# A change to a kernel

A Trainium2 kernel in raw Bass. Each change is traced through the code before it is run; then its result is given, and at the end why.

## The inputs

From the reference program:

~~~python
kernel_name = 'mk_vit_tower_cls_d1_tok_img512_r4_aca6d5'
~~~

The reference program's inputs, by name, type and shape:

~~~text
x: float32 [128, 3, 224, 224]
cls_tok: float32 [1, 1, 128]
L0_tok_conv_w: float32 [768, 128]
L0_tok_conv_b: float32 [128]
L0_tok_cls_token: float32 [1, 1, 128]
L0_tok_pos_embed: float32 [1, 197, 128]
L0_tok_ln1_w: float32 [4, 128]
L0_tok_ln1_b: float32 [4, 128]
L0_tok_qkv_w: float32 [4, 128, 384]
L0_tok_qkv_b: float32 [4, 384]
L0_tok_proj_w: float32 [4, 128, 128]
L0_tok_proj_b: float32 [4, 128]
L0_tok_ln2_w: float32 [4, 128]
L0_tok_ln2_b: float32 [4, 128]
L0_tok_fc1_w: float32 [4, 128, 256]
L0_tok_fc1_b: float32 [4, 256]
L0_tok_fc2_w: float32 [4, 256, 128]
L0_tok_fc2_b: float32 [4, 128]
L0_tok_norm_w: float32 [128]
L0_tok_norm_b: float32 [128]
L0_attn_Wx: float32 [512, 128]
L0_attn_bx: float32 [512]
L0_attn_Wfx: float32 [512, 128]
L0_attn_bfx: float32 [512]
L0_attn_Wslice: float32 [32, 64]
L0_attn_bslice: float32 [32]
L0_attn_Wq: float32 [64, 64]
L0_attn_Wk: float32 [64, 64]
L0_attn_Wv: float32 [64, 64]
L0_attn_Wout: float32 [128, 512]
L0_attn_bout: float32 [128]
L0_attn_temperature: float32 [1, 8, 1, 1]
L0_ffn_Wg: float32 [128, 16]
L0_ffn_bg: float32 [16]
L0_ffn_We: float32 [16, 128, 128]
L0_ffn_be: float32 [16, 128]
~~~

## The kernel

This version passes the check below. Parts that the changes do not touch are left out, as marked.

~~~python
import concourse.bass as bass
from concourse import mybir
from contextlib import ExitStack
def vit_slice_moe(nc, D, out):
    f32 = mybir.dt.float32
    f32r = mybir.dt.float32r
    i32 = mybir.dt.int32
    ALU = mybir.AluOpType
    ACT = mybir.ActivationFunctionType
    AX = mybir.AxisListType
    ds = bass.ds
    IMGS, _, KCH, NPATCH = D["patches"].shape
    LAYERS = D["qkv_w"].shape[0]
    DIM = 128
    HEADS = 8
    HD = DIM // HEADS
    TT = 99
# ... lines 18 to 21 left out
    NPAIR = IMGS // 2
# ... lines 23 to 25 left out
    SCALE = float(HD) ** -0.5
    NBUF = 4
    START = 24
    ctx = ExitStack()
    with ctx:
# ... lines 31 to 34 left out
        H = sb("H", [TT, 2 * IMGS, DIM])
# ... lines 36 to 39 left out
        mv = sb("mv", [TT, 2, 4, 2])
        ve = sb("ve", [TT, 2, 4])
        rstd = sb("rstd", [TT, 2, 4])
# ... lines 43 to 82 left out
        SH, SM, SD = 8, 32, 64
        SL = SH * SM
        wnorm = sb("wnorm", [TT, 2, DIM])
        bnorm = sb("bnorm", [TT, 2, DIM])
# ... lines 87 to 102 left out
        x1e = sb("x1e", [TT, 2, 4, DIM + 1])
# ... lines 104 to 129 left out
        onec = sb("onec", [TT, 1])
        mvall = sb("mvall", [TT, 2 * IMGS])
        rall = sb("rall", [TT, 2 * IMGS])
# ... lines 133 to 152 left out
        ps = ctx.enter_context(nc.psum_tensor("ps", [128, 8, 512], f32))
# ... lines 154 to 165 left out
        def counter(name):
            counters.append(sem(name))
            return counters[-1]
# ... lines 169 to 218 left out
        fin_stats = counter("fin_stats")
        fin_meanvar = counter("fin_meanvar")
        fin_var_eps = counter("fin_var_eps")
        fin_rstd = counter("fin_rstd")
        fin_normed = counter("fin_normed")
        fin_weighted = counter("fin_weighted")
        fin_done = counter("fin_done")
# ... lines 226 to 243 left out
        sl_mean = counter("sl_mean")
        sl_meanT = counter("sl_meanT")
        sl_meanT_in = counter("sl_meanT_in")
        sl_weightsT = counter("sl_weightsT")
        sl_weightsT_in = counter("sl_weightsT_in")
        sl_tokens = counter("sl_tokens")
        sl_tokens_in = counter("sl_tokens_in")
        sl_tokensT = counter("sl_tokensT")
        sl_tokensT_in = counter("sl_tokensT_in")
        sl_keys = counter("sl_keys")
        sl_keys_in = counter("sl_keys_in")
        sl_values = counter("sl_values")
        sl_values_in = counter("sl_values_in")
        sl_scores = counter("sl_scores")
        sl_scores_masked = counter("sl_scores_masked")
        sl_score_max = counter("sl_score_max")
        sl_score_negmax = counter("sl_score_negmax")
        sl_probs = counter("sl_probs")
        sl_probsT = counter("sl_probsT")
        sl_probsT_in = counter("sl_probsT_in")
        sl_prob_sums_inverted = counter("sl_prob_sums_inverted")
        sl_mixed = counter("sl_mixed")
        sl_mixed_in = counter("sl_mixed_in")
        sl_out = counter("sl_out")
        sl_bias_in = counter("sl_bias_in")
        sl_added = counter("sl_added")
        gate_stats = counter("gate_stats")
# ... lines 271 to 276 stand in the diff
        exp_normed = counter("exp_normed")
        exp_normedT = counter("exp_normedT")
        exp_normedT_in = counter("exp_normedT_in")
        exp_out = counter("exp_out")
        exp_added = counter("exp_added")
        w_in = sem("w_in")
        w_pe = sem("w_pe")
        w_dv = sem("w_dv")
        w_pl = sem("w_pl")
        g_pe = sem("g_pe")
        g_dv = sem("g_dv")
        g_act = sem("g_act")
        g_out = sem("g_out")
        g_in = sem("g_in")
        gb_in = [sem(f"gb_in{i}") for i in range(2)]
        o_out = [sem(f"o_out{i}") for i in range(2)]
        block = ctx.enter_context(nc.Block())
        def bank(i, rows, cols_):
            return ps[0:rows, i, 0:cols_]
        STEPS = HEADS
        ON_DVE = (1,)
        ON_ACT = tuple(s for s in range(STEPS) if s not in ON_DVE)
        def copied(q, s):
            mine, done = (ON_DVE, stack_by_dve) if s in ON_DVE else (ON_ACT, stack_by_act)
            return done, START + len(mine) * q + mine.index(s) + 1
        def last_read(q, s):
            return START + 16 * (q - 1) - (4 if s < 4 else 0)
        @block.sync
        def _(sp):
# ... lines 306 to 312 left out
            sp.dma_start(rowb[:, :], D["conv_b_row"].to_broadcast([TT, DIM])).then_inc(c_in, 16)
# ... lines 314 to 320 left out
            odd = H[:, :, :].rearrange("p (n two) d -> p n two d", two=2)
            sp.dma_start(odd[R_CLS:R_CLS + 1, :, 1, :], clsrow[:, 0:1, :].to_broadcast([1, IMGS, DIM])).then_inc(c_rows, 16)
            sp.dma_start(odd[R_OUT:R_OUT + 1, :, 1, :], D["cls_tok"].unsqueeze(1).to_broadcast([1, IMGS, DIM])).then_inc(c_rows, 16)
            with sp.Fori(1, IMGS // NBUF) as it:
                for b in range(NBUF):
                    sp.wait_ge(emb_done, it * NBUF + (b - NBUF + 1))
                    sp.dma_start(U[:, b * KCH * NPATCH:(b + 1) * KCH * NPATCH],
                                 D["patches"][ds(it * NBUF + b, 1)].rearrange("a p c t -> (a p) (c t)")).then_inc(p_in[b], 16)
            with sp.Fori(0, LAYERS) as L:
                lay = lambda name: D[name][ds(L, 1)].rearrange("a p n -> (a p) n")
# ... lines 331 to 333 left out
                sp.dma_start(bvrow[:, :], lay("bv_row").to_broadcast([TT, DIM])).then_inc(wa_in, 16)
                sp.dma_start(pbrow[:, :], lay("pb_row").to_broadcast([TT, DIM])).then_inc(wa_in, 16)
# ... lines 336 to 338 left out
                sp.dma_start(w2[:, :, :], D["fc2_w"][ds(L, 1)].rearrange("a (c p) n -> p (a c) n", p=128)).then_inc(wb_in, 16)
                sp.dma_start(fbrow[:, :], lay("fb_row").to_broadcast([TT, DIM])).then_inc(wb_in, 16)
            sp.wait_ge(tower_added, START + 1 + LAYERS * NPAIR)
            loads = [
                (wnorm[:, 0, :], D["norm_w_row"].to_broadcast([TT, DIM])),
                (wnorm[0:R_OUT, 1, :], D["norm_w_row"].to_broadcast([R_OUT, DIM])),
                (wnorm[R_OUT:TT, 1, :], D["zero_row"]),
                (bnorm[:, 0, :], D["norm_b_row"].to_broadcast([TT, DIM])),
                (bnorm[0:R_OUT, 1, :], D["norm_b_row"].to_broadcast([R_OUT, DIM])),
                (bnorm[R_OUT:TT, 1, :], D["cls_tok"]),
# ... lines 349 to 351 left out
                (bsl[:, :], D["bsl_row"].to_broadcast([TT, SM])),
                (rtemp[:, :], D["temp_row"].to_broadcast([128, SH])),
# ... lines 354 to 358 left out
                (borow[:, :], D["bo_row"].to_broadcast([TT, DIM])),
                (we[:, :, :], D["we"].rearrange("e d o -> d e o")),
                (wg[:, :], D["wg"]),
                (bg[:, :], D["bg_row"].to_broadcast([IMGS, NE])),
                (be[:, :], D["be"]),
                (iota[:, :], D["iota_row"].to_broadcast([IMGS, NE])),
# ... lines 365 to 372 left out
            sp.dma_start(gateb[:, :], gate_d.to_broadcast([TT, IMGS])).then_inc(g_in, 16)
            sp.dma_start(idxrow[:, :], idx_d).then_inc(g_in, 16)
            def load_gbe(p, b):
                sp.dma_start(GB[:, b, :, :], gbe_d[ds(p * 2, 2), :].unsqueeze(0).to_broadcast([TT, 2, DIM])).then_inc(gb_in[b], 16)
            sp.wait_ge(init_done, 1)
            def store(p, b):
                sp.wait_ge(exp_added, START + p + 1)
                ob = OB[:, b, :, :].rearrange("p (i two) d -> p i two d", two=2)
                dst = out[ds(p * 2, 2), :, :].rearrange("i t d -> t i d")
# ... lines 382 to 387 left out
            with sp.Fori(0, NPAIR // 2 - 1) as r:
# ... lines 389 to 398 left out
        def _(pool):
# ... lines 400 to 406 left out
            def inv_std(gp, b, s_ve, s_z, s_pw):
                pool.wait_ge(s_ve, START + gp + 1)
                pool.wait_ge(s_z, START + gp - 1)
                nc.gpsimd.tensor_tensor(rstd[:, b, :], ve[:, b, :], half[:, :], ALU.pow).then_inc(s_pw, 1)
            def add_row(gp, p, s_z, row, s_out):
                pool.wait_ge(init_done, 1)
                pool.wait_ge(s_z, START + gp + 1)
                nc.gpsimd.tensor_tensor(H[:, ds(p * 4, 4), :], H[:, ds(p * 4, 4), :],
                                        row[:, :].unsqueeze(1).to_broadcast([TT, 4, DIM]), ALU.add).then_inc(s_out, 1)
            def normed(gp, p, b):
                pool.wait_ge(att_normedT, START + gp)
                nc.gpsimd.tensor_tensor(z[:, :, :], H[:, ds(p * 4, 4), :], mv[:, b, :, 0:1].to_broadcast([TT, 4, DIM]),
                                        ALU.subtract).then_inc(att_centred, 1)
                pool.wait_ge(att_centred, START + gp + 1)
                pool.wait_ge(att_rstd, START + gp + 1)
                nc.gpsimd.tensor_tensor(z[:, :, :], z[:, :, :], rstd[:, b, :].unsqueeze(2).to_broadcast([TT, 4, DIM]),
                                        ALU.mult).then_inc(att_normed, 1)
            with pool.Fori(0, LAYERS) as L:
                g0 = L * NPAIR
                def bias(p):
                    add_row(g0 + p, p, att_normed, pbrow, att_bias_in)
                def pair(p, b):
                    pool.wait_ge(wa_in, 80 * L + 80)
                    inv_std(g0 + p, b, att_var_eps, att_normed, att_rstd)
                    normed(g0 + p, p, b)
                    bias(p)
                with pool.Fori(0, NPAIR // 2) as r:
                    for b in (0, 1):
                        pair(2 * r + b, b)
                pool.wait_ge(wb_in, 48 * L + 48)
                inv_std(g0, 0, mlp_var_eps, mlp_normed, mlp_rstd)
                with pool.Fori(0, NPAIR // 2 - 1) as r:
                    for b in (0, 1):
                        p = 2 * r + b
                        inv_std(g0 + p + 1, 1 - b, mlp_var_eps, mlp_normed, mlp_rstd)
                        add_row(g0 + p, p, mlp_normed, fbrow, mlp_bias_in)
                inv_std(g0 + NPAIR - 1, 1, mlp_var_eps, mlp_normed, mlp_rstd)
                for p in (NPAIR - 2, NPAIR - 1):
                    add_row(g0 + p, p, mlp_normed, fbrow, mlp_bias_in)
            pool.wait_ge(tower_added, START + 1 + LAYERS * NPAIR)
# ... lines 447 to 460 stand in the diff
                pool.wait_ge(sl_normed, START + f + 1)
                nc.gpsimd.tensor_tensor(H[:, ds(f * 4, 4), :], H[:, ds(f * 4, 4), :],
                                        borow[:, :].unsqueeze(1).to_broadcast([TT, 4, DIM]), ALU.add).then_inc(sl_bias_in, 1)
                pool.wait_ge(sl_max, START + f + 1)
                nc.gpsimd.tensor_tensor(lv, lv, gmx[:, :].unsqueeze(2).to_broadcast([TT, 4 * SH, SM]),
                                        ALU.subtract).then_inc(sl_shifted, 1)
                pool.wait_ge(sl_sum_inverted, START + f + 1)
                nc.gpsimd.tensor_tensor(lv, lv, grec[:, :].unsqueeze(2).to_broadcast([TT, 4 * SH, SM]),
                                        ALU.mult).then_inc(sl_weights, 1)
                if A:
                    inv_std(p + 4, b, sl_var_eps, sl_normed, sl_rstd)
            inv_std(0, 0, sl_var_eps, sl_normed, sl_rstd)
            inv_std(1, 1, sl_var_eps, sl_normed, sl_rstd)
            slice_step(-2, 0)
            slice_step(-1, 1)
            with pool.Fori(0, NPAIR // 2 - 2) as r:
                for b in (0, 1):
                    slice_step(2 * r + b, b)
            slice_step(NPAIR - 4, 0, A=False)
# ... lines 480 to 486 stand in the diff
                    pool.wait_ge(gb_in[b], 16 * r + 16)
                    pool.wait_ge(exp_normed, START + p + 1)
                    for i in range(2):
                        hh = H[:, ds(p * 4 + 2 * i, 2), :]
                        last = nc.gpsimd.tensor_tensor(hh, hh, GB[:, b, i:i + 1, :].to_broadcast([TT, 2, DIM]), ALU.add)
                    last.then_inc(exp_bias_in, 1)
        @block.vector
        def _(dve):
            dve.wait_ge(init_done, 1)
            dve.wait_ge(c_in, 160)
            nc.vector.tensor_copy(selq[:, :, :, :], U[:, 1024:2048].rearrange("p (a b c) -> p a b c", a=4, b=2)).then_inc(sel_cast, 1)
            nc.vector.tensor_copy(selk[:, :, :, :], U[:, 0:1024].rearrange("p (a b c) -> p a b c", a=4, b=2)).then_inc(sel_cast, 1)
            nc.vector.tensor_tensor(clsrow[:, 0, :], clsrow[:, 0, :], clsrow[:, 1, :], ALU.add).then_inc(add_ready, 1)
            nc.vector.tensor_tensor(addend[:, 0, :], addend[:, 0, :], rowb[:, :], ALU.add)
            nc.vector.tensor_tensor(addend[0:R_CLS, 1, :], addend[0:R_CLS, 1, :], rowb[0:R_CLS, :], ALU.add).then_inc(add_ready, 1)
            dve.wait_ge(add_ready, 2)
            with dve.Fori(0, IMGS // NBUF) as it:
                for b in range(NBUF):
                    dve.wait_ge(emb_done, it * NBUF + b + 1)
                    nc.vector.tensor_tensor(H[:, ds((it * NBUF + b) * 2, 1), :], ps[0:TT, b:b + 1, 0:DIM],
                                            addend[:, 0:1, :], ALU.add)
                    nc.vector.tensor_tensor(H[0:R_CLS, ds((it * NBUF + b) * 2 + 1, 1), :], ps[0:R_CLS, b:b + 1, DIM:2 * DIM],
                                            addend[0:R_CLS, 1:2, :], ALU.add).then_inc(embedded, 1)
            for e in range(2):
                for b in range(2):
                    nc.vector.tensor_copy(ks[96:128, b, e:HEADS:2, :],
                                          mcols[96:128, 2 + e:3 + e].unsqueeze(2).to_broadcast([32, HEADS // 2, W2]))
# ... lines 514 to 516 left out
            def stats(gp, p, b, s_bn, s_agg, s_ve, s_pw, s_z):
                dve.wait_ge(s_z, START + gp - 1)
                for t in range(4):
                    last = nc.vector.bn_stats(bnst[:, b, t, :], H[:, ds(p * 4 + t, 1), :].rearrange("p a d -> p (a d)"))
                last.then_inc(s_bn, 1)
                dve.wait_ge(s_bn, START + gp + 1)
                nc.vector.memset(spare2[:, :], 0.0)
                for t in range(4):
                    last = nc.vector.bn_aggr(mv[:, b, t, :], bnst[:, b, t, :])
                last.then_inc(s_agg, 1)
                dve.wait_ge(s_agg, START + gp + 1)
                dve.wait_ge(s_pw, START + gp - 1)
                nc.vector.tensor_scalar(ve[:, b, :], mv[:, b, :, 1], EPS, None, ALU.add).then_inc(s_ve, 1)
            def normalise(dst, p, b):
                for t in range(4):
                    last = nc.vector.tensor_scalar(dst[:, t, 0:DIM], H[:, ds(p * 4 + t, 1), :].rearrange("p a d -> p (a d)"),
                                                   mv[:, b, t, 0:1], rstd[:, b, t:t + 1], ALU.subtract, ALU.mult)
                return last
            def normed(gp, p, b, s_pw, s_z, s_tr):
                dve.wait_ge(s_pw, START + gp + 1)
                dve.wait_ge(s_tr, START + gp)
                normalise(z, p, b).then_inc(s_z, 1)
            def low_parts(gp, src, bias, hi, lo, s_hi, s_sel, s_lo, selcount):
                dve.wait_ge(s_hi, START + gp + 1)
                dve.wait_ge(s_sel, selcount)
                nc.vector.scalar_tensor_tensor(out=lo[:, :], in0=src, scalar=bias, in1=hi[:, :].bitcast(f32),
                                               op0=ALU.add, op1=ALU.subtract).then_inc(s_lo, 1)
            def prep(gp, p, b, slot):
                if slot == "stats":
                    stats(gp, p, b, att_stats, att_meanvar, att_var_eps, att_rstd, att_normed)
# ... lines 547 to 550 left out
                if isinstance(slot, int):
                    dve.wait_ge(stacked, START + STEPS * gp + slot + 1)
                    dve.wait_ge(scoresT_ready, last_read(gp, slot))
                    for e in range(2):
                        last = nc.vector.tensor_scalar(ks[0:96, b, slot - 1 + e, :], bank(P_BANK, 96, W2),
                                                       mcols[0:96, e:e + 1], None, ALU.mult)
                    last.then_inc(stack_by_dve, 1)
                if slot == "V":
                    dve.wait_ge(v_projected, START + gp + 1)
                    dve.wait_ge(values_summed, START + 8 * (gp - 1))
                    for t in range(4):
                        last = nc.vector.tensor_tensor(
                            Vx[:, b, t, :, 0:HD],
                            ps[0:TT, P_BANK + 1, t * DIM:(t + 1) * DIM].rearrange("p (h d) -> p h d", h=HEADS),
                            bvrow[:, :].rearrange("p (h d) -> p h d", h=HEADS), ALU.add)
                    last.then_inc(v_in, 1)
            def period(gp, p, b, jj, S, O, P, P2):
# ... lines 568 to 586 left out
                nx2(0, "stats")
                smx(2)
                nx(0, "qlo")
                if O:
# ... lines 591 to 595 left out
                    nc.vector.tensor_tensor(on[:, :, :].rearrange("p q (x e) -> p (q x) e", e=HD), src[:, :, 0:HD],
                                            rec[:, :].unsqueeze(2).to_broadcast([TT, 2 * HEADS, HD]),
                                            ALU.mult).then_inc(out_normed, 1)
# ... lines 599 to 602 left out
                if O:
# ... lines 604 to 606 left out
                    nc.vector.tensor_tensor(H[:, ds(tile0, 2), :], H[:, ds(tile0, 2), :],
                                            bank(R_BANK, TT, 2 * DIM).rearrange("p (a d) -> p a d", a=2),
                                            ALU.add).then_inc(att_added, 1)
# ... lines 610 to 612 left out
                if S:
# ... lines 614 to 617 left out
                    nc.vector.tensor_scalar(m2v[:, :, 0:4:2].bitcast(f32r), mxv, -1.0, None, ALU.mult).then_inc(negmax_high, 1)
                    dve.wait_ge(negmax_high, START + n + 1)
                    nc.vector.scalar_tensor_tensor(out=m2v[:, :, 1:4:2], in0=mxv, scalar=-1.0, in1=m2v[:, :, 0:4:2],
                                                   op0=ALU.mult, op1=ALU.subtract).then_inc(negmax_split, 1)
                nx(1, "V")
            with dve.Fori(0, LAYERS) as L:
# ... lines 624 to 627 left out
                for slot in ("stats", "qlo", "klo"):
                    prep(g0, 0, 0, slot)
                prep(g0 + 1, 1, 1, "stats")
# ... lines 631 to 634 left out
                with dve.Fori(0, NPAIR // 2 - 2) as r:
# ... lines 636 to 646 left out
                def resid(gp, p, b):
                    dve.wait_ge(mlp_out, START + gp + 1)
                    dve.wait_ge(mlp_bias_in, START + gp + 1)
                    nc.vector.tensor_tensor(H[:, ds(p * 4, 4), :], H[:, ds(p * 4, 4), :],
                                            bank(4 + b, TT, 512).rearrange("p (a d) -> p a d", a=4), ALU.add).then_inc(tower_added, 1)
                def step(p, b, more_stats=True, more_norm=True, back=True):
                    if more_stats:
                        stats(g0 + p + 3, p + 3, 1 - b, mlp_stats, mlp_meanvar, mlp_var_eps, mlp_rstd, mlp_normed)
                    if more_norm:
                        normed(g0 + p + 2, p + 2, b, mlp_rstd, mlp_normed, mlp_normedT)
                    if back:
                        resid(g0 + p - 1, p - 1, 1 - b)
                stats(g0, 0, 0, mlp_stats, mlp_meanvar, mlp_var_eps, mlp_rstd, mlp_normed)
                stats(g0 + 1, 1, 1, mlp_stats, mlp_meanvar, mlp_var_eps, mlp_rstd, mlp_normed)
                normed(g0, 0, 0, mlp_rstd, mlp_normed, mlp_normedT)
                stats(g0 + 2, 2, 0, mlp_stats, mlp_meanvar, mlp_var_eps, mlp_rstd, mlp_normed)
                normed(g0 + 1, 1, 1, mlp_rstd, mlp_normed, mlp_normedT)
                step(0, 0, back=False)
                with dve.Fori(0, NPAIR // 2 - 2) as r:
                    step(2 * r + 1, 1)
                    step(2 * r + 2, 0)
                for q in (NPAIR - 3, NPAIR - 2, NPAIR - 1):
                    step(q, q % 2, False, q < NPAIR - 2)
                resid(g0 + NPAIR - 1, NPAIR - 1, 1)
            dve.wait_ge(tower_added, START + 1 + LAYERS * NPAIR)
            dve.wait_ge(w_in, 16 * 22)
            dve.wait_ge(w_pl, 1)
# ... lines 674 to 695 stand in the diff
            dve.wait_ge(w_dv, 1)
            dve.wait_ge(w_pe, 1)
            nc.vector.tensor_tensor(wcomb[:, :].rearrange("p (h m) -> p h m", m=SM),
                                    bank(0, 128, SL).rearrange("p (h m) -> p h m", m=SM),
                                    rtemp[:, :].unsqueeze(2).to_broadcast([128, SH, SM]), ALU.mult)
            nc.vector.tensor_tensor(bcomb[:, :].rearrange("p (h m) -> p h m", m=SM),
                                    bank(1, TT, SL).rearrange("p (h m) -> p h m", m=SM),
                                    bsl[:, :].unsqueeze(1).to_broadcast([TT, SH, SM]), ALU.add)
            nc.vector.tensor_copy(mqk[:, :], bank(2, SD, SD))
            nc.vector.tensor_copy(wvo[:, 0:4, :], bank(3, SD, 512).rearrange("p (h n) -> p h n", n=DIM))
            nc.vector.tensor_copy(wvo[:, 4:8, :], bank(4, SD, 512).rearrange("p (h n) -> p h n", n=DIM)).then_inc(w_dv, 1)
            dve.wait_ge(w_dv, 2)
            nc.vector.tensor_tensor(bcomb[:, :].rearrange("p (h m) -> p h m", m=SM),
                                    bcomb[:, :].rearrange("p (h m) -> p h m", m=SM),
                                    rtemp[0:TT, :].unsqueeze(2).to_broadcast([TT, SH, SM]), ALU.mult).then_inc(w_dv, 1)
            dve.wait_ge(w_dv, 3)
            def heads_of(b):
                return Lw[:, b, :, :].rearrange("p t (h m) -> p (t h) m", m=SM)
            def first_a(p, b):
                stats(p, p, b, sl_stats, sl_meanvar, sl_var_eps, sl_rstd, sl_normed)
            def first_b(p, b):
                dve.wait_ge(sl_normedT, START + p - 1)
                dve.wait_ge(sl_sums, START + p - 1)
                norm_out(p, b, x1e[:, b], sl_rstd, sl_normed)
            def first_c(p, b):
                dve.wait_ge(sl_logits, START + p + 1)
                dve.wait_ge(sl_weightsT, START + p - 1)
                dve.wait_ge(sl_sums, START + p - 1)
                nc.vector.tensor_tensor(Lw[:, b, :, :], ps[0:TT, 1:3, :].rearrange("p b (t n) -> p (b t) n", n=SL),
                                        bcomb[:, :].unsqueeze(1).to_broadcast([TT, 4, SL]), ALU.add).then_inc(sl_logits_in, 1)
# ... lines 726 to 735 left out
            def second_a(p):
                dve.wait_ge(sl_sums, START + p + 1)
                tv = ps[:, 3:5, 0:2 * (DIM + 1)].rearrange("p b (c n) -> p b c n", n=DIM + 1)
                nc.vector.tensor_scalar(seps[:, :].rearrange("p (b c) -> p b c", b=2), tv[:, :, :, DIM], 1e-5, None,
                                        ALU.add).then_inc(sl_norm_eps, 1)
# ... lines 741 to 745 left out
                nc.vector.tensor_tensor(Tp[:, :, :].rearrange("p (b c) n -> p b c n", b=2), tv,
                                        srec[:, :].rearrange("p (b c) -> p b c", b=2).unsqueeze(3)
                                        .to_broadcast([128, 2, 2, DIM + 1]), ALU.mult).then_inc(sl_mean, 1)
            def second_b(p):
                dve.wait_ge(sl_tokens, START + p + 1)
                dve.wait_ge(sl_tokensT, START + p)
                for k in range(4):
                    last = nc.vector.scalar_tensor_tensor(out=tok[:, k, :], in0=bfx[:, k % 2, :], scalar=Tp[:, k, DIM:DIM + 1],
                                                          in1=ps[:, 4, k * SD:(k + 1) * SD], op0=ALU.mult, op1=ALU.add)
                last.then_inc(sl_tokens_in, 1)
            def second_c(p):
                dve.wait_ge(sl_scores, START + p + 1)
                dve.wait_ge(sl_probsT, START + p)
                nc.vector.tensor_tensor(Sm[:, :, :], bank(4, 128, 512).rearrange("p (k n) -> p k n", k=4),
                                        smask[:, :].unsqueeze(1).to_broadcast([128, 4, 128]), ALU.add).then_inc(sl_scores_masked, 1)
# ... lines 761 to 763 left out
                nc.vector.tensor_scalar(nmx[:, :], rmx[:, :], -(float(SD) ** -0.5), None, ALU.mult).then_inc(sl_score_negmax, 1)
# ... lines 765 to 767 left out
            def third_b(p):
# ... lines 769 to 771 left out
                nc.vector.tensor_tensor(Gs[:, :, :], bank(5, 128, 512).rearrange("p (k n) -> p k n", k=4),
                                        arec[:, :].unsqueeze(2).to_broadcast([128, 4, DIM]), ALU.mult).then_inc(sl_mixed_in, 1)
            def third_c(p):
                dve.wait_ge(sl_out, START + p + 1)
                dve.wait_ge(sl_bias_in, START + p + 1)
                nc.vector.tensor_tensor(H[:, ds(p * 4, 4), :], H[:, ds(p * 4, 4), :],
                                        bank(5, TT, 512).rearrange("p (a d) -> p a d", a=4), ALU.add).then_inc(sl_added, 1)
# ... lines 779 to 784 left out
                    first_max(p + 2, b)
                if T:
                    third_a(p)
                    third_b(p)
                if S:
                    second_b(p + 1)
                if Z:
                    first_b(p + 3, 1 - b)
                if F:
                    first_d(p + 2, b)
                if T:
                    third_c(p)
                if A:
                    first_a(p + 4, b)
                if S:
                    second_c(p + 1)
            first_a(0, 0)
            first_b(0, 0)
            first_a(1, 1)
            slice_step(-2, 0, T=False, S=False)
            slice_step(-1, 1, T=False)
            with dve.Fori(0, NPAIR // 2 - 2) as r:
                for b in (0, 1):
                    slice_step(2 * r + b, b)
            slice_step(NPAIR - 4, 0, A=False)
            slice_step(NPAIR - 3, 1, Z=False, A=False)
# ... lines 811 to 830 stand in the diff
            nc.vector.tensor_tensor(lg[:, :], bank(1, IMGS, NE), bg[:, :], ALU.add).then_inc(g_dv, 1)
            dve.wait_ge(g_dv, 2)
            nc.vector.max(top[:, :], lg[:, :]).then_inc(g_dv, 1)
            dve.wait_ge(g_dv, 3)
            nc.vector.max_index(topi[:, :], top[:, :], lg[:, :])
            nc.vector.tensor_scalar(ntop[:, :], top[:, 0:1], -1.0, None, ALU.mult).then_inc(g_dv, 1)
            dve.wait_ge(g_dv, 4)
            nc.vector.tensor_copy(topf[:, :], topi[:, 0:1]).then_inc(g_dv, 1)
            dve.wait_ge(g_act, 1)
            nc.vector.reciprocal(gate[:, :], lsum[:, :]).then_inc(g_dv, 1)
            dve.wait_ge(g_dv, 6)
            nc.vector.tensor_scalar(onehot[:, :], iota[:, :], topf[:, :], gate[:, :], ALU.is_equal, ALU.mult).then_inc(g_dv, 1)
            dve.wait_ge(g_pe, 3)
            nc.vector.tensor_copy(onehotT[:, :], bank(2, NE, IMGS)).then_inc(g_dv, 1)
            dve.wait_ge(g_pe, 4)
            nc.vector.tensor_copy(gbe[:, :], bank(3, IMGS, DIM)).then_inc(g_dv, 1)
            dve.wait_ge(g_in, 32)
            def renorm(p):
                dve.wait_ge(exp_normedT, START + p)
                for t in range(4):
                    last = nc.vector.tensor_scalar(z[:, t, :], H[:, ds(p * 4 + t, 1), :].rearrange("p a d -> p (a d)"),
                                                   mvall[:, ds(p * 4 + t, 1)], rall[:, ds(p * 4 + t, 1)],
                                                   ALU.subtract, ALU.mult)
                last.then_inc(exp_normed, 1)
            def gated(p, b, r):
                dve.wait_ge(exp_out, START + p + 1)
                dve.wait_ge(exp_bias_in, START + p + 1)
                dve.wait_ge(o_out[b], START + 64 * r)
                for i in range(2):
                    last = nc.vector.scalar_tensor_tensor(
                        out=OB[:, b, 2 * i:2 * i + 2, :], in0=ps[0:TT, 2 + b, 2 * i * DIM:(2 * i + 2) * DIM].rearrange("p (t d) -> p t d", t=2),
                        scalar=gateb[:, ds(p * 2 + i, 1)], in1=H[:, ds(p * 4 + 2 * i, 2), :],
                        op0=ALU.mult, op1=ALU.add)
                last.then_inc(exp_added, 1)
            renorm(0)
            with dve.Fori(0, NPAIR // 2 - 1) as r:
# ... lines 867 to 874 left out
        def _(act):
            act.wait_ge(init_done, 1)
            act.wait_ge(c_in, 160)
            def prep(gp, b, slot):
                if slot == "yT":
                    act.wait_ge(att_normedT, START + gp + 1)
                    act.wait_ge(v_projected, START + gp)
                    nc.scalar.activation(yT[:, :], bank(P_BANK, 128, W2), ACT.Identity,
                                         bias=cols[:, 1:2], scale=cols[:, 0:1]).then_inc(att_affine, 1)
                if slot == "qhi":
                    act.wait_ge(q_projected, START + gp + 1)
                    act.wait_ge(stacked, START + 8 * gp)
                    nc.scalar.activation(qhi[:, :], bank(P_BANK + 1, 128, W2), ACT.Identity,
                                         bias=cols[:, 2:3]).then_inc(q_high, 1)
                if slot == "khi":
                    act.wait_ge(k_projected, START + gp + 1)
                    act.wait_ge(stacked, START + 8 * gp)
                    nc.scalar.activation(khi[:, :], bank(P_BANK, 128, W2), ACT.Identity,
                                         bias=cols[:, 3:4]).then_inc(k_high, 1)
                if slot in ON_ACT:
                    act.wait_ge(stacked, START + STEPS * gp + slot + 1)
                    act.wait_ge(scoresT_ready, last_read(gp, slot))
                    if slot % 2 == 0:
                        nc.scalar.activation(qs[:, b, slot // 2, :], bank(P_BANK + 1, 128, W2), ACT.Identity).then_inc(stack_by_act, 1)
                    else:
                        for e in range(2):
                            last = nc.scalar.activation(ks[0:96, b, slot - 1 + e, :], bank(P_BANK, 96, W2), ACT.Identity,
                                                        scale=mcols[0:96, e:e + 1])
                        last.then_inc(stack_by_act, 1)
            def period(gp, b, jj, S, T, O, P):
# ... lines 905 to 910 left out
                def negmax(hf):
                    if T:
                        act.wait_ge(negmaxT, START + 2 * s_img + hf + 1)
                        nc.scalar.activation(qs[96:128, sb_, 2 * hf:2 * hf + 2, sj * NT:(sj + 1) * NT],
                                             ps[96:128, R_BANK, 0:W2].rearrange("p (t c) -> p t c", t=2),
                                             ACT.Identity).then_inc(negmax_in, 1)
                def expo(v):
                    if T:
# ... lines 919 to 921 left out
                        nc.scalar.activation(PT[:, v % 4, :], bank(T_BANK + v % 2, TT, W2), ACT.Exp,
                                             scale=SCALE).then_inc(probs_ready, 1)
                nx(0, "yT")
                negmax(0)
                if O:
                    act.wait_ge(values_summed, START + 4 * (n - 2) + 4)
                    act.wait_ge(out_tokens, START + n - 2)
                    nc.scalar.activation(oraw[:, :], bank(O_BANK, 128, W2), ACT.Identity).then_inc(out_copied, 1)
# ... lines 930 to 936 left out
                if O:
                    act.wait_ge(out_normedT, START + n - 1)
                    act.wait_ge(projected, START + n - 2)
                    nc.scalar.activation(onT[:, :], bank(R_BANK, 128, NT), ACT.Identity).then_inc(out_normedT_in, 1)
# ... lines 941 to 951 left out
            with act.Fori(0, LAYERS) as L:
# ... lines 953 to 959 left out
                with act.Fori(0, NPAIR // 2 - 1) as r:
# ... lines 961 to 969 left out
                def yTb(gp):
                    act.wait_ge(mlp_normedT, START + gp + 1)
                    act.wait_ge(mlp_hidden, START + 2 * gp)
                    nc.scalar.activation(yT[:, :], bank(0, 128, W2), ACT.Identity,
                                         bias=cols[:, 5:6], scale=cols[:, 4:5]).then_inc(mlp_affine, 1)
# ... lines 975 to 982 left out
                with act.Fori(0, NPAIR // 2 - 1) as r:
# ... lines 984 to 992 left out
            def first_x(p):
                act.wait_ge(sl_normedT, START + p + 1)
                act.wait_ge(sl_logits, START + p)
                nc.scalar.activation(yT[:, :], bank(0, 128, W2), ACT.Identity).then_inc(sl_normedT_in, 1)
            def copy(dst, src, done):
                nc.scalar.activation(dst, src, ACT.Identity).then_inc(done, 1)
            def slice_step(p, b, T=True, S=True, F=True, Z=True):
# ... lines 1000 to 1012 left out
                    nc.scalar.activation(Lw[:, b, :, :], Lw[:, b, :, :], ACT.Exp).then_inc(sl_exp, 1)
                if S:
                    act.wait_ge(sl_tokensT, START + q + 1)
                    act.wait_ge(sl_scores, START + q)
                    copy(tokT[:, :], bank(3, SD, 512), sl_tokensT_in)
                    act.wait_ge(sl_keys, START + q + 1)
                    copy(AT[:, :], bank(4, SD, 512), sl_keys_in)
                if Z:
                    first_x(p + 3)
                if S:
                    act.wait_ge(sl_values, START + q + 1)
                    act.wait_ge(sl_mixed, START + q)
                    copy(Us[:, :, :], bank(3, 128, 512).rearrange("p (k n) -> p k n", k=4), sl_values_in)
                    act.wait_ge(sl_score_negmax, START + q + 1)
                    act.wait_ge(sl_prob_sums_inverted, START + q)
                    for k in range(4):
                        last = nc.scalar.activation(Sm[:, k, :], Sm[:, k, :], ACT.Exp, bias=nmx[:, k:k + 1],
                                                    scale=float(SD) ** -0.5, accum_out=asum[:, k:k + 1])
                    last.then_inc(sl_probs, 1)
            first_x(0)
            slice_step(-2, 0, T=False, S=False)
            slice_step(-1, 1, T=False)
            with act.Fori(0, NPAIR // 2 - 2) as r:
                for b in (0, 1):
                    slice_step(2 * r + b, b)
            slice_step(NPAIR - 4, 0)
# ... lines 1039 to 1044 stand in the diff
                for b in (0, 1):
                    p = 2 * r + b
                    act.wait_ge(exp_normedT, START + p + 1)
                    act.wait_ge(exp_out, START + p - 1)
                    nc.scalar.activation(zT[:, b, :], bank(b, 128, W2), ACT.Identity).then_inc(exp_normedT_in, 1)
        @block.tensor
        def _(pe):
            pe.wait_ge(init_done, 1)
            pe.wait_ge(c_in, 160)
            with pe.Fori(0, IMGS // NBUF) as it:
                for b in range(NBUF):
                    pe.wait_ge(p_in[b], 16 * it + 16)
                    pe.wait_ge(embedded, START + it * NBUF + (b - NBUF + 1))
                    for t, rows in ((0, TT), (1, R_CLS)):
                        for c in range(KCH):
                            last = nc.tensor.matmul(ps[0:rows, b, t * DIM:(t + 1) * DIM],
                                                    patch[:, b, c, t * TT:t * TT + rows], wc[:, c, :],
                                                    start=(c == 0), stop=(c == KCH - 1))
                    last.then_inc(emb_done, 1)
            def prep(gp, b, slot):
                if slot == "tr":
                    pe.wait_ge(att_normed, START + gp + 1)
                    pe.wait_ge(*copied(gp - 1, STEPS - 1))
                    for t in range(4):
                        last = nc.tensor.transpose(ps[:, P_BANK, t * TT:(t + 1) * TT], z[:, t, :], ident[0:TT, 0:TT])
                    last.then_inc(att_normedT, 1)
# ... lines 1071 to 1225 left out
            with pe.Fori(0, LAYERS) as L:
# ... lines 1227 to 1233 left out
                with pe.Fori(0, NPAIR // 2 - 1) as r:
# ... lines 1235 to 1267 left out
                with pe.Fori(0, NPAIR // 2 - 1) as r:
# ... lines 1269 to 1289 left out
            def first_t(p, b):
                pe.wait_ge(sl_normed, START + p + 1)
                pe.wait_ge(sl_normedT_in, START + p)
                for t in range(4):
                    last = nc.tensor.transpose(ps[:, 0, t * TT:(t + 1) * TT], x1e[:, b, t, 0:DIM], ident[0:TT, 0:TT])
# ... lines 1295 to 1302 left out
            def second_sums(p, b):
# ... lines 1304 to 1306 left out
                for i in range(2):
                    for c in range(2):
                        for t in range(2):
                            last = nc.tensor.matmul(ps[:, 3 + i, c * (DIM + 1):(c + 1) * (DIM + 1)],
                                                    Lw[:, b, 2 * i + t, c * 128:(c + 1) * 128], x1e[:, b, 2 * i + t, :],
# ... lines 1312 to 1389 left out
                    second_weights(p + 1, 1 - b)
                    second_sumsT(p + 1)
                if T:
                    third_values(p)
                if S:
                    second_tokens(p + 1)
                if T:
                    third_out(p, b, 0)
                if S:
                    second_tokensT(p + 1)
                if T:
                    third_out(p, b, 1)
                if S:
                    second_keys(p + 1)
                if Z:
                    first_t(p + 3, 1 - b)
                if S:
                    second_values(p + 1)
                    second_scores(p + 1)
            first_t(0, 0)
            slice_step(-2, 0, T=False, S=False)
            slice_step(-1, 1, T=False)
            with pe.Fori(0, NPAIR // 2 - 2) as r:
                for b in (0, 1):
                    slice_step(2 * r + b, b)
            slice_step(NPAIR - 4, 0)
# ... lines 1416 to 1428 stand in the diff
            nc.tensor.matmul(bank(1, IMGS, NE), means[:, :], wg[:, :], start=True, stop=True).then_inc(g_pe, 1)
            pe.wait_ge(g_dv, 7)
            nc.tensor.transpose(bank(2, NE, IMGS), onehot[:, :], ident[0:IMGS, 0:IMGS]).then_inc(g_pe, 1)
            pe.wait_ge(g_dv, 8)
            nc.tensor.matmul(bank(3, IMGS, DIM), onehotT[:, :], be[:, :], start=True, stop=True).then_inc(g_pe, 1)
            pe.wait_ge(g_dv, 9)
            pe.wait_ge(g_in, 32)
            def turn(p, b):
                pe.wait_ge(exp_normed, START + p + 1)
                pe.wait_ge(exp_normedT_in, START + p - 1)
                for t in range(4):
                    last = nc.tensor.transpose(ps[:, b, t * TT:(t + 1) * TT], z[:, t, :], ident[0:TT, 0:TT])
                last.then_inc(exp_normedT, 1)
            def expert(p, b):
                pe.wait_ge(exp_normedT_in, START + p + 1)
                pe.wait_ge(exp_added, START + p - 1)
                for i in range(2):
                    e = pe.value_load(idxrow[0:1, ds(p * 2 + i, 1)], min_val=0, max_val=NE - 1)
                    for t in (2 * i, 2 * i + 1):
                        last = nc.tensor.matmul(ps[0:TT, 2 + b, t * DIM:(t + 1) * DIM], zT[:, b, t * TT:(t + 1) * TT],
                                                we[:, ds(e, 1), :].rearrange("p a n -> p (a n)"), start=True, stop=True)
                last.then_inc(exp_out, 1)
            turn(0, 0)
            with pe.Fori(0, NPAIR // 2 - 1) as r:
                for b in (0, 1):
                    expert(2 * r + b, b)
# ... lines 1455 to 1465 left out
        for which, part, col, row in (
            (0, 0, 0, a), (0, 0, 16, a), (0, 1, 32, a), (0, 1, 48, b), (0, 0, 64, b), (0, 0, 80, b),
            (1, 0, 0, a), (1, 1, 16, a), (1, 0, 32, a), (1, 0, 48, b), (1, 0, 64, b), (1, 1, 80, b),
        ):
# ... lines 1470 to 1476 left out
def _inputs(x, cls_tok, a):
    import numpy as np
    B, C, S, _ = x.shape
# ... lines 1480 to 1489 left out
    SM, SD = at("Wslice").shape
# ... lines 1491 to 1521 left out
    B, NT, DIM = x.shape[0], 198, cls_tok.shape[2]
# ... lines 1523 to 1526 left out
~~~

## The check

Each version is built for the chip and then run in the instruction-level simulator with its race detector on. The run must end, and the outputs must be finite and agree with the reference within bounds. A version can fail by a data race, a semaphore race, a deadlock, NaN or inf, wrong values, a read of memory that it has not written, or a refusal by the build. The simulator fills memory that was never written with NaN and refuses most reads of bytes that still belong to an earlier tile. The race detector takes semaphore waits and drains, with what follows from them, as order. Queue order serves between TensorE's matmuls and transposes, except in the row-tile case below; on another engine it does not order a compute instruction's write after an earlier compute instruction's read, whatever the distance. It also counts as data races, when nothing orders them, two engines on one PSUM bank and 32-partition quadrant, reads included; two matmuls from different row tiles of one tiling mode into one bank and quadrant; and two Pool instructions in which different Q7 cores both read or both write the same 16 partitions, the cores being counted from each operand's start partition. A wait on an engine's compute instruction covers its earlier compute instructions. Most reads of SBUF or PSUM bytes last written under another tensor's name are refused, padding included.

## Change 1, to the kernel above

~~~diff
--- before.py
+++ after.py
@@ -271,6 +271,8 @@
         gate_meanvar = counter("gate_meanvar")
         gate_var_eps = counter("gate_var_eps")
         gate_rstd = counter("gate_rstd")
+        gate_kept = counter("gate_kept")
+        gate_centred = counter("gate_centred")
         gate_normed = counter("gate_normed")
         gate_sums = counter("gate_sums")
         exp_bias_in = counter("exp_bias_in")
@@ -447,14 +449,20 @@
             pool.wait_ge(w_in, 16 * 22)
             nc.gpsimd.memset(x1e[:, :, :, DIM:DIM + 1], 1.0)
             nc.gpsimd.memset(onec[:, :], 1.0).then_inc(w_pl, 1)
-            with pool.Fori(0, NPAIR // 2) as r:
+            def last_weight(p, b):
+                pool.wait_ge(fin_normed, START + p + 1)
+                for i in range(2):
+                    two = x1e[:, b, 2 * i:2 * i + 2, 0:DIM]
+                    last = nc.gpsimd.tensor_tensor(two, two, wnorm[:, :, :], ALU.mult)
+                last.then_inc(fin_weighted, 1)
+            inv_std(0, 0, fin_var_eps, fin_normed, fin_rstd)
+            with pool.Fori(0, NPAIR // 2 - 1) as r:
                 for b in (0, 1):
-                    p = 2 * r + b
-                    inv_std(p, b, fin_var_eps, fin_normed, fin_rstd)
-                    pool.wait_ge(fin_normed, START + p + 1)
-                    zp = z[:, :, :].rearrange("p (i t) d -> p i (t d)", i=2)
-                    nc.gpsimd.tensor_tensor(zp, zp, wnorm[:, :, :].rearrange("p t d -> p (t d)").unsqueeze(1)
-                                            .to_broadcast([TT, 2, 2 * DIM]), ALU.mult).then_inc(fin_weighted, 1)
+                    inv_std(2 * r + b + 1, 1 - b, fin_var_eps, fin_normed, fin_rstd)
+                    last_weight(2 * r + b, b)
+            inv_std(NPAIR - 1, 1, fin_var_eps, fin_normed, fin_rstd)
+            last_weight(NPAIR - 2, 0)
+            last_weight(NPAIR - 1, 1)
             def slice_step(p, b, A=True):
                 f = p + 2
                 lv = Lw[:, b, :, :].rearrange("p t (h m) -> p (t h) m", m=SM)
@@ -480,7 +488,12 @@
             slice_step(NPAIR - 3, 1, A=False)
             with pool.Fori(0, NPAIR // 2) as r:
                 for b in (0, 1):
-                    inv_std(2 * r + b, b, gate_var_eps, gate_normed, gate_rstd)
+                    p = 2 * r + b
+                    pool.wait_ge(gate_kept, START + p - 1)
+                    inv_std(p, b, gate_var_eps, gate_normed, gate_rstd)
+                    pool.wait_ge(gate_sums, START + p - 1)
+                    nc.gpsimd.tensor_tensor(x1e[:, b, :, 0:DIM], H[:, ds(p * 4, 4), :],
+                                            mv[:, b, :, 0:1].to_broadcast([TT, 4, DIM]), ALU.subtract).then_inc(gate_centred, 1)
             with pool.Fori(0, NPAIR // 2) as r:
                 for b in (0, 1):
                     p = 2 * r + b
@@ -674,22 +687,28 @@
             def norm_out(p, b, dst, s_pw, s_z):
                 dve.wait_ge(s_pw, START + p + 1)
                 normalise(dst, p, b).then_inc(s_z, 1)
-            def last_norm(p, b, more):
-                dve.wait_ge(fin_done, START + p)
-                norm_out(p, b, z, fin_rstd, fin_normed)
-                if more:
-                    stats(p + 1, p + 1, 1 - b, fin_stats, fin_meanvar, fin_var_eps, fin_rstd, fin_normed)
+            def last_norm(p, b):
+                norm_out(p, b, x1e[:, b], fin_rstd, fin_normed)
+            def last_bias(p, b):
                 dve.wait_ge(fin_weighted, START + p + 1)
-                hp = H[:, ds(p * 4, 4), :].rearrange("p (i t) d -> p i (t d)", i=2)
-                nc.vector.tensor_tensor(hp, z[:, :, :].rearrange("p (i t) d -> p i (t d)", i=2),
-                                        bnorm[:, :, :].rearrange("p t d -> p (t d)").unsqueeze(1)
-                                        .to_broadcast([TT, 2, 2 * DIM]), ALU.add).then_inc(fin_done, 1)
-            stats(0, 0, 0, fin_stats, fin_meanvar, fin_var_eps, fin_rstd, fin_normed)
+                for i in range(2):
+                    last = nc.vector.tensor_tensor(H[:, ds(p * 4 + 2 * i, 2), :], x1e[:, b, 2 * i:2 * i + 2, 0:DIM],
+                                                   bnorm[:, :, :], ALU.add)
+                last.then_inc(fin_done, 1)
+            def fin_stats_of(p, b):
+                stats(p, p, b, fin_stats, fin_meanvar, fin_var_eps, fin_rstd, fin_normed)
+            fin_stats_of(0, 0)
+            fin_stats_of(1, 1)
+            last_norm(0, 0)
             with dve.Fori(0, NPAIR // 2 - 1) as r:
                 for b in (0, 1):
-                    last_norm(2 * r + b, b, True)
-            last_norm(NPAIR - 2, 0, True)
-            last_norm(NPAIR - 1, 1, False)
+                    p = 2 * r + b
+                    fin_stats_of(p + 2, b)
+                    last_norm(p + 1, 1 - b)
+                    last_bias(p, b)
+            last_norm(NPAIR - 1, 1)
+            last_bias(NPAIR - 2, 0)
+            last_bias(NPAIR - 1, 1)
             dve.wait_ge(fin_done, START + NPAIR)
             nc.vector.reciprocal(rtemp[:, :], rtemp[:, :])
             nc.vector.tensor_copy(bxw[:, :, :], bx[:, :].unsqueeze(2).to_broadcast([SD, SH, TT])).then_inc(w_dv, 1)
@@ -811,20 +830,21 @@
             slice_step(NPAIR - 2, 0, F=False, Z=False, A=False)
             slice_step(NPAIR - 1, 1, S=False, F=False, Z=False, A=False)
             dve.wait_ge(sl_added, START + NPAIR)
-            def gate_pair(p, b, more):
-                if more:
-                    stats(p + 1, p + 1, 1 - b, gate_stats, gate_meanvar, gate_var_eps, gate_rstd, gate_normed)
+            def keep(p, b):
                 dve.wait_ge(gate_rstd, START + p + 1)
-                dve.wait_ge(gate_sums, START + p)
-                normalise(z, p, b)
                 nc.vector.tensor_copy(mvall[:, ds(p * 4, 4)], mv[:, b, :, 0])
-                nc.vector.tensor_copy(rall[:, ds(p * 4, 4)], rstd[:, b, :]).then_inc(gate_normed, 1)
-            stats(0, 0, 0, gate_stats, gate_meanvar, gate_var_eps, gate_rstd, gate_normed)
+                nc.vector.tensor_copy(rall[:, ds(p * 4, 4)], rstd[:, b, :]).then_inc(gate_kept, 1)
+            def gate_stats_of(p, b):
+                dve.wait_ge(gate_kept, START + p - 1)
+                stats(p, p, b, gate_stats, gate_meanvar, gate_var_eps, gate_rstd, gate_normed)
+            gate_stats_of(0, 0)
             with dve.Fori(0, NPAIR // 2 - 1) as r:
                 for b in (0, 1):
-                    gate_pair(2 * r + b, b, True)
-            gate_pair(NPAIR - 2, 0, True)
-            gate_pair(NPAIR - 1, 1, False)
+                    gate_stats_of(2 * r + b + 1, 1 - b)
+                    keep(2 * r + b, b)
+            gate_stats_of(NPAIR - 1, 1)
+            keep(NPAIR - 2, 0)
+            keep(NPAIR - 1, 1)
             dve.wait_ge(g_pe, 1)
             nc.vector.tensor_scalar(means[:, :], bank(0, 128, IMGS), 1.0 / NT, None, ALU.mult).then_inc(g_dv, 1)
             dve.wait_ge(g_pe, 2)
@@ -1039,6 +1059,13 @@
             slice_step(NPAIR - 3, 1, Z=False)
             slice_step(NPAIR - 2, 0, F=False, Z=False)
             slice_step(NPAIR - 1, 1, S=False, F=False, Z=False)
+            with act.Fori(0, NPAIR // 2) as r:
+                for b in (0, 1):
+                    act.wait_ge(gate_centred, START + 2 * r + b + 1)
+                    for t in range(4):
+                        last = nc.scalar.activation(x1e[:, b, t, 0:DIM], x1e[:, b, t, 0:DIM], ACT.Identity,
+                                                    scale=rstd[:, b, t:t + 1])
+                    last.then_inc(gate_normed, 1)
             act.wait_ge(g_dv, 4)
             nc.scalar.activation(lge[:, :], lg[:, :], ACT.Exp, bias=ntop[:, :], accum_out=lsum[:, :]).then_inc(g_act, 1)
             with act.Fori(0, NPAIR // 2) as r:
@@ -1416,13 +1443,15 @@
             slice_step(NPAIR - 3, 1, Z=False)
             slice_step(NPAIR - 2, 0, F=False, Z=False)
             slice_step(NPAIR - 1, 1, S=False, F=False, Z=False)
-            with pe.Fori(0, NPAIR) as p:
-                pe.wait_ge(gate_normed, START + p + 1)
-                for i in range(2):
-                    for t in range(2):
-                        last = nc.tensor.matmul(ps[:, 0, ds(p * 2 + i, 1)], z[:, 2 * i + t, :], onec[:, :],
-                                                start=(t == 0), stop=(t == 1))
-                last.then_inc(gate_sums, 1)
+            with pe.Fori(0, NPAIR // 2) as r:
+                for b in (0, 1):
+                    p = 2 * r + b
+                    pe.wait_ge(gate_normed, START + p + 1)
+                    for i in range(2):
+                        for t in range(2):
+                            last = nc.tensor.matmul(ps[:, 0, ds(p * 2 + i, 1)], x1e[:, b, 2 * i + t, 0:DIM], onec[:, :],
+                                                    start=(t == 0), stop=(t == 1))
+                    last.then_inc(gate_sums, 1)
             pe.wait_ge(gate_sums, START + NPAIR)
             nc.tensor.matmul(ps[0:1, 1, 0:1], onec[:, :], onec[:, :], start=True, stop=True).then_inc(g_pe, 1)
             pe.wait_ge(g_dv, 1)
~~~

### Trace

1. Hunks in order.
- Counters: adds `gate_kept` and `gate_centred`.
- Pool, final norm: the weight multiply moves from `z` to `x1e[:, b, .., 0:DIM]`, in two instructions per pair; `inv_std` runs one pair ahead.
- Pool, gate: a `gate_kept` wait, `inv_std`, a `gate_sums` wait, and a subtract from `H` into `x1e[:, b]`, raising `gate_centred`.
- DVE, final norm: `last_norm` writes `x1e[:, b]`, `last_bias` reads it and writes `H`; the wait on `fin_done` before each norm is removed; stats run two pairs ahead.
- DVE, gate: `keep` copies `mv` and `rstd` to `mvall` and `rall`; stats are guarded by `gate_kept`.
- ACT: scales `x1e` in place by `rstd`, raising `gate_normed`.
- PE: sums from `x1e[:, b]` into bank 0 instead of from `z`.

2. Legality. The Pool operands are `x1e`, `wnorm`, `H` and `mv`, all SBUF. The shapes agree: [TT,2,DIM] by [TT,2,DIM], and [TT,4,DIM] with `mv[:, b, :, 0:1]` broadcast. The ACT scale `rstd[:, b, t:t + 1]` is one value per partition, which the Trainium skill's ScalarE page allows as a pointer operand. The matmul has 99 contraction rows and gives 128 output rows by one column. There is no new tensor, so no space question arises.

3. Does the final norm deadlock? Trip p=0: DVE has done stats 0, stats 1 and norm 0 (`fin_normed` = START+1). `fin_stats_of(2)` needs `fin_normed` ≥ START+1 and `fin_rstd` ≥ START+1; Pool's leading `inv_std(0)` gives the latter. `last_norm(1)` needs `fin_rstd` START+2; Pool's `inv_std(1)` needs `fin_var_eps` START+2 (stats 1) and `fin_normed` START. `last_bias(0)` needs `fin_weighted` START+1, which follows norm 0. A middle trip is the same shifted. At the tail, Pool's `inv_std(NPAIR-1)` needs stats NPAIR-1, done in the last trip, and `fin_normed` START+NPAIR-2. There is no cycle.

4. Are the shared statistics safe? Stats p+2 overwrite `bnst`, `mv` and `ve` of slot b. `dve.wait_ge(s_z, START + gp - 1)` asks for START+p+1, which is norm p, the last reader of `mv` slot b. `dve.wait_ge(s_pw, START + gp - 1)` covers Pool's read of `ve`. Pool writes `rstd` slot b for p+2 after `s_z` START+p+1, so norm p has read it. These close.

5. Pool's weight against DVE: `pool.wait_ge(fin_normed, START + p + 1)` orders it after norm p. `last_bias(p)` waits for `fin_weighted` START+p+1, so it reads finished products. Its write of `H` pair p follows norm p's read through that chain. `bnorm` and `wnorm` loads are covered by the `w_in` waits on both engines.

6. Is the reuse of `x1e` slots ordered without the old `dve.wait_ge(fin_done, START + p)`? Norm p+1 writes slot 1-b, which `last_bias(p-1)` read earlier on the same DVE queue. Under the check, a queue outside TensorE does not order a compute instruction's write after an earlier compute instruction's read, so a wait or an explicit drain is needed.
In the loop, trip p=2: `last_bias(1)` ended trip 1, then `fin_stats_of(4, 0)` runs its bn_stats and executes `dve.wait_ge(s_bn, START + gp + 1)`. That waits for a compute instruction later than `last_bias(1)`, and a wait on an engine's compute instruction covers its earlier compute instructions. So `last_norm(3, 1)`, which overwrites slot 1, is ordered. All loop trips close through the stats waits.

7. The tail has no stats between. The last trip is p = NPAIR-3, b=1: `fin_stats_of(NPAIR-1, 1)`, `last_norm(NPAIR-2, 0)`, `last_bias(NPAIR-3, 1)`. This last reads `x1e[:, 1, 0:2]` and `x1e[:, 1, 2:4]`. The next DVE work is `last_norm(NPAIR - 1, 1)`, which writes `x1e[:, 1, t, 0:DIM]` for t=0..3: the same bytes.
The only wait between them is `dve.wait_ge(s_pw, START + p + 1)`, so `fin_rstd` ≥ START+NPAIR. What stands behind that value? Pool's `inv_std(NPAIR - 1, 1, ...)`, which waited for `fin_var_eps` START+NPAIR and `fin_normed` START+NPAIR-2. The first comes from the stats of NPAIR-1, issued before `last_bias(NPAIR-3)`; the second from norm NPAIR-3, earlier still. Pool's preceding `last_weight(NPAIR-3, 1)` waits only for `fin_normed` START+NPAIR-2 and is a cause of the bias, not a result of it.

8. Could another edge order the two? `last_bias(NPAIR-3)` raises only `fin_done`, and the first wait on `fin_done` is `dve.wait_ge(fin_done, START + NPAIR)`, after all three tail calls. No Pool instruction of this phase waits for `fin_done`. The loop exit is not shown to be a drain or a barrier; other phases of the kernel carry explicit waits across their loop ends. The Trainium skill's VectorE page warns that the per-instruction pipeline flush is no data-visibility fence, and states no ordering that would excuse this pair. So the write of slot 1 after its read has no order. It does not depend on image count: for any NPAIR with a loop trip, the last one ends with a slot-1 bias.

9. The rest of the tail: `last_bias(NPAIR - 2, 0)` reads slot 0, `last_bias(NPAIR - 1, 1)` reads slot 1 after `fin_weighted` START+NPAIR. Slot 0's next write is `first_b(0, 0)`, after the `fin_done` START+NPAIR wait. That closes.

10. Gate phase. Pool's `inv_std(p)` rewrites `rstd` slot b: `gate_kept` START+p-1 covers `keep(p-2)`, and `gate_normed` START+p-1 covers ACT's scaling of p-2. `x1e` slot b is rewritten after `gate_sums` START+p-1, the PE reads of p-2. The `mv` rewrite by stats p waits for `gate_kept` and `gate_normed` START+p-1; the latter follows ACT, which follows `gate_centred`, so Pool's read of `mv` is over. DVE at p=0: stats 0, stats 1, keep 0; stats 2 needs `gate_normed` START+1, which needs Pool's pair 0 and ACT only. No cycle.

11. ACT's `x1e` update waits for `gate_centred`, which follows `inv_std(p)` on the same Pool queue, so `rstd` is covered. PE writes bank 0 after `gate_normed`, an ACT instruction later than the last `first_x` read of that bank. The experts' later Pool add into `H` follows `exp_normed`, which is behind `g_in` and all the gate sums, so the centring reads are done.

12. Forecast: deadlock, legality and the gate phase close. One certain fault remains: at the end of the final norm, `last_norm(NPAIR - 1, 1)` overwrites `x1e` slot 1 with no wait covering the read by `last_bias(NPAIR-3, 1)`. The values would probably be right in queue order, but the race detector should report a data race there, independent of schedule.

Verdict before the run: it fails with a data race (chance of passing: 6 in 100).

### Result

The version failed with a data race.

~~~text
RaceCondition: Single-core race (core 0)
WRITE(x1e) without proper synchronization with prior op READ(x1e) which is DVE instruction #16385, but this WRITE is only synchronized with DVE instructions through #16380.
Prior Instruction I-2577 : DVE TensorTensor wait:S[fin_weighted]>=R[DVE_tmp_2461] out=[dt.float32@H_set:R[DVE_tmp_2473][[32768, 99], [1, 256]]] in=[dt.float32@x1e_set+516:[[1032, 99], [129, 2], [1, 128]], dt.float32@bnorm_set:[[256, 99], [1, 256]]] op=AluOpType.add 
Current Instruction I-2582 : DVE TensorScalarPtr wait:S[fin_rstd]>=88 out=[dt.float32@x1e_set+516:[[1032, 99], [1, 128]]] in=[dt.float32@H_set+32256:[[32768, 99], [1, 128]], dt.float32@mv_set+8:[[16, 99], [1, 1]], dt.float32@rstd_set+4:[[8, 99], [1, 1]]] op0=AluOpType.subtract reverse0=False op1=AluOpType.mult reverse1=False apply_transpose=False is_tensor_scalar_addr=False is_scalar_tensor_tensor=False is_tensor_tensor_scan=False negate_second_output=False 
~~~

## Why change 1 failed

Another version passed the same check. Against the failing version:

~~~diff
--- before.py
+++ after.py
@@ -688,6 +688,7 @@
                 dve.wait_ge(s_pw, START + p + 1)
                 normalise(dst, p, b).then_inc(s_z, 1)
             def last_norm(p, b):
+                dve.wait_ge(fin_done, START + p - 1)
                 norm_out(p, b, x1e[:, b], fin_rstd, fin_normed)
             def last_bias(p, b):
                 dve.wait_ge(fin_weighted, START + p + 1)
~~~

The last loop trip of the final norm runs `fin_stats_of(p + 2, b)`, `last_norm(p + 1, 1 - b)`, `last_bias(p, b)` with b = 1. The tail then calls `last_norm(NPAIR - 1, 1)`, which overwrites the `x1e` slot that this bias reads.

The message fits. `x1e_set+516` is slot 1 (4 × 129). `H_set+32256` is tile 252, so p = 63, NPAIR = 64, and `fin_rstd` ≥ 88 is START + 64. The latest DVE instruction behind that wait is the one in stats 63 that raises `fin_var_eps`; the `fin_normed` wait of the same `inv_std` leads only to norm 61, which is earlier. Four normalise instructions for pair 62 follow, then the first bias instruction: exactly #16380 to #16385. In earlier trips the wait on `s_bn` inside the intervening stats ordered the reuse.

The deciding rule is the check's, confirmed by the message: DVE queue order does not order a write after an earlier read.

The repair's `dve.wait_ge(fin_done, START + p - 1)` asks for START + 62 at p = 63, which `last_bias(61, 1)` raises. It is a true completion order, so it cures the race.

On a chip (not run) harm is unlikely: the skill pages call the Vector queue strict FIFO and measure only stale reads after writes. No page settles a write after a read.

The trace in hindsight. Steps 6 to 8 decided it: the stats waits protect the loop trips, the tail has none, and `fin_rstd` START+NPAIR traces back at the latest to stats NPAIR-1, issued before the bias. The message's 88, slot 1 and #16380 against #16385 confirm this. Step 8 rested partly on an unseen point, "The loop exit is not shown to be a drain or a barrier"; the message settles that the exit gave no order here.

To carry over. When a software-pipelined DVE loop reuses a double-buffered slot and an explicit completion wait is dropped, check the peeled tail separately: stats waits that ordered the reuse in each trip may be absent there.
